# A change to a kernel

A Trainium2 kernel in raw Bass. Each change is traced through the code before it is run; then its result is given, and at the end why.

## The kernel

This version passes the check below.

~~~python
from contextlib import ExitStack
import concourse.bass as bass
from concourse import mybir
P = 128
QUAD = 32
WHOLE = 12
PE_TAKES = {"whole": 1.31, "group": 0.45, "fill": 0.92, "tiles": 0.33, "layer1": 2.6, "layer2": 1.75, "layer3": 0.45}
HANDS_TAKE = {"whole": 1.9, "group": 0.5, "fill": 0.35, "tiles": 0.55, "layer1": 0.6, "layer2": 0.4, "layer3": 0.3}
PACKING = 2.3
HAND_OVER = 0.25
PACK_LATER = 4
LAYERS = ("tiles", "layer1", "layer2", "layer3")
FINAL_MARGIN = 2.5
GATHER = 1.038
FIRST_LANDING = 4.8
FIRST_TABLE, PREPARED = 6.5, 11.2
def landing(count):
    return max(FIRST_LANDING + GATHER * count, 11.0 + 0.83 * count)
def plan_steps(ahead, n_whole, groups, n_chunks, n_fills):
    streams = [
        [("group", n) for n in range(len(groups))],
        [("fill", (c, f)) for c in range(n_chunks) for f in range(n_fills)],
        [(step, n_chunks - 1) for step in LAYERS],
        [(step, c) for c in range(n_chunks - 1) for step in LAYERS],
        [("whole", (k, h)) for k in range(n_whole) for h in range(2)],
    ]
    gathers = [sum(end - first for _, first, end in groups[:n + 1]) for n in range(len(groups))]
    never = float("inf")
    now, hands = 0.0, PREPARED
    done = {}
    prepared = {(k, h): FIRST_TABLE + (PREPARED - FIRST_TABLE) * k / (ahead - 1) for k in range(ahead) for h in range(2)}
    plan, banks, half_done, to_pack = [], [], False, None
    def ready(step, x):
        if step == "group":
            return never if half_done else landing(gathers[x])
        if step == "whole":
            return prepared[x]
        bank_free = done[banks[-2]] if step in ("fill", "tiles") and len(banks) > 1 else 0.0
        if step == "fill":
            needed = [("group", n) for n, (c, _, _) in enumerate(groups) if c == x[0]]
            if x[0] > 0:
                needed.append(("whole", (n_whole - 1, 1)))
        elif step == "tiles":
            needed = [("pack", x)] + [("layer1", x - 1)] * (x > 0)
        else:
            n = LAYERS.index(step)
            needed = [(LAYERS[n - 1], x)] + [(after, x - 1) for after in LAYERS[n + 1:n + 2] if x > 0]
        return max([bank_free] + [done.get(s, never) for s in needed])
    final = landing(gathers[-1]) + FINAL_MARGIN
    def start(stream):
        step, x = stream[0]
        at = max(now, ready(step, x))
        if step in ("layer1", "layer2") and x < n_chunks - 1 and streams[1] and at + PE_TAKES[step] > final:
            return never
        return at
    while any(streams):
        best = min((stream for stream in streams if stream), key=start)
        step, x = best.pop(0)
        now = max(now, ready(step, x)) + PE_TAKES[step]
        if step == "whole":
            half_done = x[1] == 0
            done[step, x] = now + HAND_OVER + HANDS_TAKE["group"]
            if x[0] + ahead < n_whole:
                hands += HANDS_TAKE[step]
                prepared[x[0] + ahead, x[1]] = hands + HAND_OVER
        else:
            free = now if step == "group" else max(now, hands)
            done[step, x] = free + HANDS_TAKE[step] + 2 * HAND_OVER
            if step != "group":
                hands = free + HANDS_TAKE[step] + HAND_OVER
        if step in ("fill", "tiles"):
            banks.append((step, x))
        plan.append((step, x, round(now, 1)))
        if step == "fill" and x[1] == n_fills - 1:
            to_pack = (x[0], len(plan) + PACK_LATER * (x[0] == 0))
        if to_pack and len(plan) >= to_pack[1]:
            c = to_pack[0]
            plan.append(("pack", c, round(hands, 1)))
            hands = max(hands, done["fill", (c, n_fills - 1)]) + PACKING
            done["pack", c] = hands + HAND_OVER
            to_pack = None
    return [(step, x) for step, x, _ in plan], plan
def slot_order(row_counts):
    small = sorted(range(len(row_counts)), key=lambda f: (row_counts[f], f))[:WHOLE]
    return sorted(small) + [f for f in range(len(row_counts)) if f not in small]
def pair_places(n_slots, at):
    places = []
    for j in range(1, n_slots, 2):
        places.append((j, at, j + 1))
        at += 2 * (j + 1)
    return places, at
def dlrm_tower_kernel(nc, dense, ids, ids_whole, tables, w1, b1, w2, b2, w3, out):
    F32, F32R, I32 = mybir.dt.float32, mybir.dt.float32r, mybir.dt.int32
    ALU, ACT = mybir.AluOpType, mybir.ActivationFunctionType
    NF = len(tables)
    NG = NF - WHOLE
    B, NDENSE = dense.shape
    H1, H2 = w2.shape
    CHUNKS = B // P
    T1, T2 = H1 // P, H2 // P
    SQ = P // QUAD
    NQ = P // SQ
    TG = 4
    GROUPS = [(c, first, min(first + TG, NF)) for c in range(CHUNKS)
              for first in range(WHOLE if c else 0, NF, TG)]
    B1 = B - P
    ROWBUFS = 2
    TABLEBUFS = 5
    PARTBUFS = 3
    AHEAD = PARTBUFS - 1
    FILLG = 8
    FILLS = NQ // FILLG
    TROWS = tables[0].shape[0]
    BLOCKS = -(-TROWS // P)
    TP = TROWS // BLOCKS
    assert all(t.shape[0] == TROWS for t in tables[:WHOLE]) and TP * BLOCKS == TROWS
    PLACES, NPACKED = pair_places(NF, NDENSE)
    KT = -(-NPACKED // P)
    KSIZE = [min(P, NPACKED - k * P) for k in range(KT)]
    HALF = T1 // 2
    assert HALF == T2 == 2 and NF <= QUAD and NF % 2 == 1
    ACT_BLOCKS = 2
    DVE_BLOCKS = BLOCKS - ACT_BLOCKS
    HALVES = [list(range(h * DVE_BLOCKS // 2, (h + 1) * DVE_BLOCKS // 2)) + [DVE_BLOCKS + h] for h in range(2)]
    assert ACT_BLOCKS == 2 and DVE_BLOCKS % 2 == 0
    plan = plan_steps(AHEAD, WHOLE, GROUPS, CHUNKS, FILLS)[0]
    turns = [(step, x[0] if step == "whole" else x) for step, x in plan
             if step == "group" or step == "whole" and x[1] == 1]
    def groups_of(c):
        return [n for n in range(len(GROUPS)) if GROUPS[n][0] == c]
    turn_at = {t: n for n, t in enumerate(turns)}
    fills = [(step, x) for step, x in plan if step in ("fill", "tiles")]
    fill_at = {t: n for n, t in enumerate(fills)}
    with ExitStack() as ctx:
        def sb(name, shape, dt=F32):
            return ctx.enter_context(nc.sbuf_tensor(name, shape, dt))
        def psum(name, shape):
            return ctx.enter_context(nc.psum_tensor(name, shape, F32))
        def sem(name):
            return ctx.enter_context(nc.semaphore(name))
        ids_sb = sb("ids_sb", [P, NF + (CHUNKS - 1) * NG], I32)
        ident = sb("ident", [P, P])
        rows = sb("rows", [P, ROWBUFS, NF, P])
        rows_t = sb("rows_t", [P, CHUNKS, P, NF])
        ids_wide = sb("ids_wide", [TP, TABLEBUFS, B1], I32)
        row_no = sb("row_no", [TP, BLOCKS])
        minus_row_no = sb("minus_row_no", [TP, BLOCKS])
        distance = sb("distance", [TP, ACT_BLOCKS, B1])
        table_sb = sb("table_sb", [TP, TABLEBUFS, BLOCKS * P])
        table_hi = sb("table_hi", [TP, PARTBUFS, BLOCKS * P], F32R)
        table_lo = sb("table_lo", [TP, PARTBUFS, BLOCKS * P], F32R)
        onehot = sb("onehot", [TP, PARTBUFS, BLOCKS, B1], F32R)
        prods = sb("prods", [P, NF, NQ])
        packed = sb("packed", [P, CHUNKS, NPACKED])
        packed_t = sb("packed_t", [P, KT, P])
        w1_sb = sb("w1_sb", [P, KT, H1])
        w2_sb = sb("w2_sb", [P, T1, H2])
        w3_sb = sb("w3_sb", [P, T2])
        b1_sb = sb("b1_sb", [P, T1])
        b2_sb = sb("b2_sb", [P, T2])
        h1_sb = sb("h1_sb", [P, T1, P])
        h2_sb = sb("h2_sb", [P, T2, P])
        y_sb = sb("y_sb", [1, B])
        turned_ps = [psum(f"turned_ps{i}", [P, TG, P]) for i in range(2)]
        ids_ps = [psum(f"ids_ps{i}", [P, B]) for i in range(2)]
        SPLIT_J = 11
        DVE_PLACES = [x for x in PLACES if x[0] < SPLIT_J]
        ACT_PLACES = [x for x in PLACES if x[0] >= SPLIT_J]
        prod_ps = [psum(f"prod_ps{i}", [P, 4, P]) for i in range(2)]
        mlp_ps = [psum("mlp_ps_dve", [P, 4, P]), psum("mlp_ps_act", [P, 4, P])]
        row_ps = ids_ps[0][0:TP, 0:BLOCKS]
        def flip_ps(c, i):
            return mlp_ps[i][:].rearrange("p a b -> p (a b)") if c == 0 else ids_ps[i][:]
        def mlp_bank(c, i):
            return turned_ps[i] if c == CHUNKS - 1 else mlp_ps[i]
        def h1_ps(c, t):
            return mlp_bank(c, t // HALF)[:, t % HALF, :]
        def h2_ps(c, u):
            return mlp_bank(c, u)[:, HALF, :]
        def y_ps(c):
            return mlp_bank(c, 0)[0:1, HALF + 1, :]
        ids_in = sem("ids_in")
        ids_wide_in = [sem(f"ids_wide_in{k}") for k in range(WHOLE)]
        table_in = [sem(f"table_in{k}") for k in range(WHOLE)]
        layer_in = sem("layer_in")
        ident_zero = sem("ident_zero")
        ident_ready = sem("ident_ready")
        row_no_ready = sem("row_no_ready")
        minus_row_no_ready = sem("minus_row_no_ready")
        pads_ready = sem("pads_ready")
        gathered = [sem(f"gathered_c{c}_s{first}") for c, first, _ in GROUPS]
        rows_placed = sem("rows_placed")
        hi_made = sem("hi_made")
        lo_made = sem("lo_made")
        distance_made = sem("distance_made")
        dve_onehot = sem("dve_onehot")
        act_onehot = sem("act_onehot")
        product_done = sem("product_done")
        turned = sem("turned")
        act_turned = sem("act_turned")
        dve_turned = sem("dve_turned")
        filled = sem("filled")
        dve_fill = sem("dve_fill")
        act_fill = sem("act_fill")
        flipped = sem("flipped")
        dve_packed = sem("dve_packed")
        act_packed = sem("act_packed")
        tiles_copied = sem("tiles_copied")
        layer1 = sem("layer1")
        dve_h1 = sem("dve_h1")
        act_h1 = sem("act_h1")
        layer2 = sem("layer2")
        dve_h2 = sem("dve_h2")
        act_h2 = sem("act_h2")
        layer3 = sem("layer3")
        y_copied = sem("y_copied")
        y_out = sem("y_out")
        LAYER_IN = 16 * 6
        def wait(eng, semaphore, value):
            if value > 0:
                eng.wait_ge(semaphore, value)
        def bank(step, x):
            return prod_ps[fill_at[step, x] % 2]
        def fill_bank(x):
            return bank("fill", x)[:].rearrange("p a b -> p (a b)")[:, 0:FILLG * QUAD].rearrange(
                "p (m j) -> p m j", j=QUAD)
        def dve_turns(n):
            return n > turn_at["whole", WHOLE - 1] and n % 2 == 1
        def wait_turns(eng, n):
            by_dve = sum(dve_turns(i) for i in range(n + 1))
            eng.wait_ge(act_turned, n + 1 - by_dve)
            wait(eng, dve_turned, by_dve)
        def copy_group(copy, n):
            c, first, end = GROUPS[n]
            return copy(rows_t[:, c, :, first:end],
                        turned_ps[turn_at["group", n] % 2][:, 0:end - first, :].rearrange("d f b -> d b f"))
        def bank_free(eng, step, x):
            n = fill_at[step, x] - 2
            if n >= 0:
                before, y = fills[n]
                if before == "tiles":
                    eng.wait_ge(tiles_copied, y + 1)
                else:
                    eng.wait_ge((dve_fill, act_fill)[y[1] % 2], FILLS // 2 * y[0] + y[1] // 2 + 1)
        block = ctx.enter_context(nc.Block())
        @block.sync
        def _(sp):
            sp.dma_start(ids_sb[:], ids).then_inc(ids_in, 16)
            for k in range(WHOLE):
                if k >= TABLEBUFS:
                    sp.wait_ge(lo_made, k - TABLEBUFS + 1)
                    sp.wait_ge(dve_onehot, 2 * (k - TABLEBUFS + 1))
                    sp.wait_ge(distance_made, ACT_BLOCKS * (k - TABLEBUFS + 1))
                sp.dma_start(ids_wide[:, k % TABLEBUFS, :],
                             ids_whole[k:k + 1, :].to_broadcast([TP, B1])).then_inc(ids_wide_in[k], 16)
                sp.dma_start(table_sb[:, k % TABLEBUFS, :],
                             tables[k].rearrange("(p b) d -> p (b d)", b=BLOCKS)).then_inc(table_in[k], 16)
                if k == 7:
                    sp.dma_start(w1_sb[:], w1.rearrange("(k p) n -> p k n", p=P)).then_inc(layer_in, 16)
                    sp.dma_start(w2_sb[:], w2.rearrange("(t p) n -> p t n", p=P)).then_inc(layer_in, 16)
                    sp.dma_start(w3_sb[:], w3).then_inc(layer_in, 16)
                    sp.dma_start(b1_sb[:], b1).then_inc(layer_in, 16)
                    sp.dma_start(b2_sb[:], b2).then_inc(layer_in, 16)
                    sp.dma_start(packed[:, :, 0:NDENSE],
                                 dense.rearrange("(c p) k -> p c k", p=P)).then_inc(layer_in, 16)
            sp.wait_ge(y_copied, CHUNKS)
            sp.dma_start(out.rearrange("(a b) o -> a (b o)", a=1), y_sb[:]).then_inc(y_out, 16)
            sp.wait_ge(y_out, 16)
        @block.gpsimd
        def _(pool):
            nc.gpsimd.iota(row_no[:], pattern=[[1, BLOCKS]], base=0, channel_multiplier=BLOCKS,
                           allow_small_or_imprecise_dtypes=True).then_inc(row_no_ready, 1)
            nc.gpsimd.memset(ident[:], 0.0).then_inc(ident_zero, 1)
            pool.wait_ge(ident_zero, 1)
            nc.gpsimd.affine_select(out=ident[:], in_=ident[:], compare_op=ALU.not_equal, fill=1.0, base=0,
                                    pattern=[[-1, P]], channel_multiplier=1).then_inc(ident_ready, 1)
            pool.wait_ge(ids_in, 16)
            column = 0
            for n, (c, first, end) in enumerate(GROUPS):
                if c >= ROWBUFS:
                    pool.wait_ge(turned, 1 + max(m for m, (c1, first1, _) in enumerate(GROUPS)
                                                 if c1 == c - ROWBUFS and first1 < end))
                for slot in range(first, end):
                    nc.gpsimd.indirect_dma_start(
                        out=rows[:, c % ROWBUFS, slot, :], out_offset=None, in_=tables[slot][:, :],
                        in_offset=bass.IndirectOffsetOnAxis(ap=ids_sb[:, column:column + 1], axis=0)
                    ).then_inc(gathered[n], 16)
                    column += 1
        @block.tensor
        def _(pe):
            def turn_bank(n):
                if n >= 2:
                    wait_turns(pe, n - 2)
                return turned_ps[n % 2]
            def whole(x):
                k, h = x
                ps = turn_bank(turn_at["whole", k])
                for part, made in ((table_hi, hi_made), (table_lo, lo_made)):
                    pe.wait_ge(made, k + 1)
                    for b in HALVES[h]:
                        if part is table_hi:
                            if b < DVE_BLOCKS:
                                pe.wait_ge(dve_onehot, 2 * k + h + 1)
                            else:
                                pe.wait_ge(act_onehot, k + 1)
                        last = nc.tensor.matmul(
                            ps[:].rearrange("d a b -> d (a b)")[:, 0:B1],
                            part[:, k % PARTBUFS, b * P:(b + 1) * P], onehot[:, k % PARTBUFS, b, :],
                            start=(b == HALVES[0][0] and part is table_hi),
                            stop=(b == HALVES[1][-1] and part is table_lo))
                last.then_inc(product_done, 1)
            def group(n):
                c, first, end = GROUPS[n]
                ps = turn_bank(turn_at["group", n])
                pe.wait_ge(gathered[n], 16 * (end - first))
                for slot in range(first, end):
                    last = nc.tensor.transpose(ps[:, slot - first, :], rows[:, c % ROWBUFS, slot, :], ident[:])
                last.then_inc(turned, 1)
            def fill(x):
                c, f = x
                if f == 0:
                    needed = [turn_at["group", n] for n in groups_of(c)]
                    if c > 0:
                        needed.append(turn_at["whole", WHOLE - 1])
                    wait_turns(pe, max(needed))
                bank_free(pe, "fill", x)
                for k in range(FILLG):
                    m = FILLG * f + k
                    for s in range(SQ):
                        sample = rows_t[:, c, SQ * m + s, :]
                        last = nc.tensor.matmul(fill_bank(x)[QUAD * s:QUAD * s + NF - 1, k, 1:NF],
                                                sample[:, 0:NF - 1], sample[:, 1:NF], start=True, stop=True)
                last.then_inc(filled, 1)
            def tiles(c):
                bank_free(pe, "tiles", c)
                pe.wait_ge(dve_packed, c + 1)
                pe.wait_ge(act_packed, c + 1)
                if c == 0:
                    pe.wait_ge(layer_in, LAYER_IN)
                for k in range(KT):
                    last = nc.tensor.transpose(bank("tiles", c)[0:KSIZE[k], k, :],
                                               packed[:, c, k * P:k * P + KSIZE[k]], ident[:])
                last.then_inc(filled, 1)
            def layer1_(c):
                if c < CHUNKS - 1:
                    wait(pe, act_h2, c)
                    wait(pe, y_copied, c)
                else:
                    wait_turns(pe, len(turns) - 1)
                pe.wait_ge(tiles_copied, c + 1)
                for t in range(T1):
                    for k in range(KT):
                        last = nc.tensor.matmul(h1_ps(c, t), w1_sb[0:KSIZE[k], k, t * P:(t + 1) * P],
                                                packed_t[0:KSIZE[k], k, :], start=(k == 0), stop=(k == KT - 1))
                    if t % HALF == HALF - 1:
                        last.then_inc(layer1, 1)
            def layer2_(c):
                pe.wait_ge(dve_h1, HALF * (c + 1))
                for u in range(T2):
                    for t in range(T1):
                        if u == 0 and t >= HALF:
                            pe.wait_ge(act_h1, HALF * c + t - HALF + 1)
                        last = nc.tensor.matmul(h2_ps(c, u), w2_sb[:, t, u * P:(u + 1) * P], h1_sb[:, t, :],
                                                start=(t == 0), stop=(t == T1 - 1))
                    last.then_inc(layer2, 1)
            def layer3_(c):
                pe.wait_ge(dve_h2, c + 1)
                pe.wait_ge(act_h2, c + 1)
                for u in range(T2):
                    last = nc.tensor.matmul(y_ps(c), w3_sb[:, u:u + 1], h2_sb[:, u, :],
                                            start=(u == 0), stop=(u == T2 - 1))
                last.then_inc(layer3, 1)
            pe.wait_ge(ident_ready, 1)
            pe.wait_ge(pads_ready, 2)
            steps = {"whole": whole, "group": group, "fill": fill, "tiles": tiles,
                     "layer1": layer1_, "layer2": layer2_, "layer3": layer3_}
            for step, x in plan:
                if step in steps:
                    steps[step](x)
        def copy_fill(copy, x):
            samples = slice(x[1] * FILLG, (x[1] + 1) * FILLG)
            return copy(prods[:, 1:NF, samples].rearrange("p j m -> p m j"), fill_bank(x)[:, :, 1:NF])
        def copy_pairs(copy, c, i, j, at, width):
            first = QUAD * (j - (1, SPLIT_J)[i])
            return copy(packed[:, c, at:at + 2 * width].rearrange("p (a i) -> p a i", a=2),
                        flip_ps(c, i)[:, first:first + 2 * QUAD].rearrange("p (j i) -> p j i", i=QUAD)[:, :, 0:width])
        @block.vector
        def _(dve):
            def fill(x):
                c, f = x
                if f == 0:
                    wait(dve, flipped, 2 * c)
                if f % 2 == 0:
                    dve.wait_ge(filled, fill_at["fill", x] + 1)
                    copy_fill(nc.vector.tensor_copy, x).then_inc(dve_fill, 1)
            def group(n):
                if dve_turns(turn_at["group", n]):
                    dve.wait_ge(turned, n + 1)
                    copy_group(nc.vector.tensor_copy, n).then_inc(dve_turned, 1)
            def flip(c, i, first, end):
                at = QUAD * (first - (1, SPLIT_J)[i])
                nc.vector.transpose(flip_ps(c, i)[:, at:at + QUAD * (end - first)],
                                    prods[:, first:end, :].rearrange("p j m -> p (j m)")).then_inc(flipped, 1)
            def pack(c):
                dve.wait_ge(dve_fill, FILLS // 2 * (c + 1))
                dve.wait_ge(act_fill, FILLS // 2 * (c + 1))
                if c == 1:
                    dve.wait_ge(dve_onehot, 2 * WHOLE)
                elif c > 1:
                    dve.wait_ge(act_packed, c)
                    dve.wait_ge(dve_packed, c)
                flip(c, 1, SPLIT_J, NF)
                flip(c, 0, 1, SPLIT_J)
                dve.wait_ge(flipped, 2 * c + 2)
                for place in DVE_PLACES:
                    last = copy_pairs(nc.vector.tensor_copy, c, 0, *place)
                last.then_inc(dve_packed, 1)
            def layer1_(c):
                wait(dve, layer2, 2 * c)
                dve.wait_ge(layer1, 2 * c + 1)
                for t in range(HALF):
                    nc.vector.tensor_scalar(h1_sb[:, t, :], h1_ps(c, t), b1_sb[:, t:t + 1], 0.0,
                                            ALU.add, ALU.max).then_inc(dve_h1, 1)
            def layer2_(c):
                wait(dve, layer3, c)
                dve.wait_ge(layer2, T2 * c + 1)
                nc.vector.tensor_scalar(h2_sb[:, 0, :], h2_ps(c, 0), b2_sb[:, 0:1], 0.0,
                                        ALU.add, ALU.max).then_inc(dve_h2, 1)
            def layer3_(c):
                dve.wait_ge(layer3, c + 1)
                nc.vector.tensor_copy(y_sb[:, c * P:(c + 1) * P], y_ps(c)).then_inc(y_copied, 1)
            for ps in prod_ps:
                nc.vector.memset(ps[:], 0.0).then_inc(pads_ready, 1)
            dve.wait_ge(row_no_ready, 1)
            nc.vector.tensor_copy(row_ps, row_no[:]).then_inc(rows_placed, 1)
            dve.wait_ge(rows_placed, 1)
            def rest(k):
                dve.wait_ge(hi_made, k + 1)
                dve.wait_ge(table_in[k], 16)
                wait(dve, product_done, 2 * (k - PARTBUFS + 1))
                nc.vector.tensor_tensor(table_lo[:, k % PARTBUFS, :], table_sb[:, k % TABLEBUFS, :],
                                        table_hi[:, k % PARTBUFS, :].bitcast(F32), ALU.subtract).then_inc(lo_made, 1)
            def onehots(k, h):
                dve.wait_ge(ids_wide_in[k], 16)
                blocks = HALVES[h][:-1]
                shape = [TP, len(blocks), B1]
                nc.vector.tensor_tensor(
                    onehot[:, k % PARTBUFS, blocks[0]:blocks[-1] + 1, :],
                    ids_wide[:, k % TABLEBUFS, :].unsqueeze(1).to_broadcast(shape),
                    row_ps[:, blocks[0]:blocks[-1] + 1].unsqueeze(2).to_broadcast(shape),
                    ALU.is_equal).then_inc(dve_onehot, 1)
            def whole(x):
                k, h = x[0] + AHEAD, x[1]
                if k < WHOLE:
                    if h == 0:
                        rest(k)
                    onehots(k, h)
            for k in range(AHEAD):
                onehots(k, 0)
                onehots(k, 1)
                rest(k)
            steps = {"whole": whole, "group": group, "fill": fill, "pack": pack,
                     "layer1": layer1_, "layer2": layer2_, "layer3": layer3_}
            for step, x in plan:
                if (step, x) == ("fill", (0, 0)):
                    dve.wait_ge(layer_in, LAYER_IN)
                if step in steps:
                    steps[step](x)
        @block.scalar
        def _(act):
            def whole(x):
                k, h = x
                if h == 0 and k + AHEAD < WHOLE:
                    split(k + AHEAD)
                    distances(k + AHEAD)
                elif k + AHEAD < WHOLE:
                    onehots(k + AHEAD)
                if h == 1:
                    act.wait_ge(product_done, 2 * (k + 1))
                    nc.scalar.copy(rows_t[:, 1:, :, k].rearrange("d c b -> d (c b)"),
                                   turned_ps[turn_at["whole", k] % 2][:].rearrange("d a b -> d (a b)")[:, 0:B1]
                                   ).then_inc(act_turned, 1)
            def group(n):
                if not dve_turns(turn_at["group", n]):
                    act.wait_ge(turned, n + 1)
                    copy_group(nc.scalar.copy, n).then_inc(act_turned, 1)
            def split(k):
                act.wait_ge(table_in[k], 16)
                wait(act, product_done, 2 * (k - PARTBUFS + 1))
                nc.scalar.copy(table_hi[:, k % PARTBUFS, :], table_sb[:, k % TABLEBUFS, :]).then_inc(hi_made, 1)
            def distances(k):
                act.wait_ge(ids_wide_in[k], 16)
                wait(act, act_onehot, k)
                for i in range(ACT_BLOCKS):
                    b = DVE_BLOCKS + i
                    nc.scalar.activation(distance[:, i, :], ids_wide[:, k % TABLEBUFS, :], ACT.Abs,
                                         bias=minus_row_no[:, b:b + 1]).then_inc(distance_made, 1)
            def onehots(k):
                act.wait_ge(distance_made, ACT_BLOCKS * (k + 1))
                nc.scalar.activation(onehot[:, k % PARTBUFS, DVE_BLOCKS:BLOCKS, :], distance[:], ACT.Relu,
                                     bias=1.0, scale=-1.0).then_inc(act_onehot, 1)
            def fill(x):
                c, f = x
                if f == 0:
                    wait(act, flipped, 2 * c)
                if f % 2 == 1:
                    act.wait_ge(filled, fill_at["fill", x] + 1)
                    copy_fill(nc.scalar.copy, x).then_inc(act_fill, 1)
            def pack(c):
                act.wait_ge(flipped, 2 * c + 1)
                for place in ACT_PLACES:
                    last = copy_pairs(nc.scalar.copy, c, 1, *place)
                last.then_inc(act_packed, 1)
            def tiles(c):
                wait(act, layer1, 2 * c)
                act.wait_ge(filled, fill_at["tiles", c] + 1)
                for k in range(KT):
                    last = nc.scalar.copy(packed_t[0:KSIZE[k], k, :], bank("tiles", c)[0:KSIZE[k], k, :])
                last.then_inc(tiles_copied, 1)
            def layer1_(c):
                wait(act, layer2, 2 * c)
                act.wait_ge(layer1, 2 * c + 2)
                for t in range(HALF, T1):
                    nc.scalar.activation(h1_sb[:, t, :], h1_ps(c, t), ACT.Relu,
                                         bias=b1_sb[:, t:t + 1]).then_inc(act_h1, 1)
            def layer2_(c):
                wait(act, layer3, c)
                act.wait_ge(layer2, T2 * c + 2)
                nc.scalar.activation(h2_sb[:, 1, :], h2_ps(c, 1), ACT.Relu, bias=b2_sb[:, 1:2]).then_inc(act_h2, 1)
            act.wait_ge(row_no_ready, 1)
            nc.scalar.activation(minus_row_no[:], row_no[:], ACT.Identity, scale=-1.0).then_inc(minus_row_no_ready, 1)
            act.wait_ge(minus_row_no_ready, 1)
            for k in range(AHEAD):
                distances(k)
                split(k)
                onehots(k)
            steps = {"whole": whole, "group": group, "fill": fill, "pack": pack, "tiles": tiles,
                     "layer1": layer1_, "layer2": layer2_}
            for n, (step, x) in enumerate(plan):
                if step == "fill" and x == (0, 0):
                    act.wait_ge(layer_in, LAYER_IN)
                if step in steps:
                    steps[step](x)
def kernel(**inputs):
    import numpy as np
    import concourse.bacc as bacc
    from concourse.bass_utils import run_bass_kernel_spmd
    a = {k: np.asarray(v) for k, v in inputs.items()}
    B, NF = a["ids"].shape
    order = slot_order([a[f"tbl_{f}"].shape[0] for f in range(NF)])
    ids = a["ids"][:, order].reshape(B // P, P // QUAD, QUAD, NF).transpose(0, 2, 1, 3).reshape(B // P, P, NF)
    n_dense = a["dense_ctx"].shape[1]
    places, n_packed = pair_places(NF, n_dense)
    n_rows = a["W_top1"].shape[0]
    w1 = np.zeros((-(-n_packed // P) * P, a["W_top1"].shape[1]), a["W_top1"].dtype)
    for first, at, width in places:
        for j in (first, first + 1):
            for i in range(j):
                lo, hi = sorted((order[i], order[j]))
                w1[at + (j - first) * width + i] = a["W_top1"][hi * (hi - 1) // 2 + lo]
    w1[:n_dense] = a["W_top1"][n_rows - n_dense:]
    arrays = {
        "dense": a["dense_ctx"],
        "ids": np.ascontiguousarray(np.concatenate([ids[0]] + [ids[c][:, WHOLE:] for c in range(1, B // P)], axis=1)),
        "ids_whole": np.ascontiguousarray(ids[1:, :, :WHOLE].transpose(2, 0, 1).reshape(WHOLE, B - P)),
        "w1": w1, "w2": a["W_top2"],
        "w3": np.ascontiguousarray(a["W_top3"].reshape(-1, P).T),
        "b1": np.ascontiguousarray(a["b_top1"].reshape(-1, P).T),
        "b2": np.ascontiguousarray(a["b_top2"].reshape(-1, P).T),
        **{f"tbl_{f}": a[f"tbl_{f}"] for f in range(NF)},
    }
    nc = bacc.Bacc("TRN2", target_bir_lowering=False, num_devices=1)
    ap = {k: nc.dram_tensor(f"in_{k}", v.shape, mybir.dt.from_np(v.dtype), kind="ExternalInput").ap()
          for k, v in arrays.items()}
    out = nc.dram_tensor("out_y", (B, 1), mybir.dt.float32, kind="ExternalOutput").ap()
    dlrm_tower_kernel(nc, ap["dense"], ap["ids"], ap["ids_whole"], [ap[f"tbl_{f}"] for f in order],
                      ap["w1"], ap["b1"], ap["w2"], ap["b2"], ap["w3"], out)
    r = run_bass_kernel_spmd(nc, [{f"in_{k}": v for k, v in arrays.items()}], core_ids=[0])
    return r.results[0]["out_y"]
~~~

## The check

Each version is built for the chip and then run in the instruction-level simulator with its race detector on. The run must end, and the outputs must be finite and agree with the reference within bounds. A version can fail by a data race, a semaphore race, a deadlock, NaN or inf, wrong values, a read of memory that it has not written, or a refusal by the build. The simulator fills memory that was never written with NaN and refuses most reads of bytes that still belong to an earlier tile.

## Change 1, to the kernel above

~~~diff
--- before.py
+++ after.py
@@ -3,7 +3,7 @@
 from concourse import mybir
 P = 128
 QUAD = 32
-WHOLE = 12
+WHOLE = 11
 PE_TAKES = {"whole": 1.31, "group": 0.45, "fill": 0.92, "tiles": 0.33, "layer1": 2.6, "layer2": 1.75, "layer3": 0.45}
 HANDS_TAKE = {"whole": 1.9, "group": 0.5, "fill": 0.35, "tiles": 0.55, "layer1": 0.6, "layer2": 0.4, "layer3": 0.3}
 PACKING = 2.3
~~~

### Trace

1. The diff has one hunk: `WHOLE` 12 → 11. It alters the split in `slot_order`, `GROUPS` of chunks above 0, `NG`, `ids_sb` width, the semaphores `ids_wide_in`, `table_in` and `gathered`, the `w1` row order and, through `plan_steps(AHEAD, WHOLE, ...)`, the issue order on PE, DVE and ACT. No buffer changes slot count.

2. Shapes. `NF` and `B` are not printed. `flip(c, 1, SPLIT_J, NF)` fills 32*(NF-11) columns of a 512-column bank, so NF ≤ 27, and NF is odd. `ids_ps` [P,B] in one bank gives B ≤ 512. The numbers below take 27 and 512. Groups of chunk 1 become 11-15, 15-19, 19-23, 23-27, four full groups. `ids_sb` goes from 72 to 75 columns, 12 bytes more per partition.

3. Do host and kernel still agree on columns? `ids` concatenates `[:, WHOLE:]` per chunk and `column` advances in `GROUPS` order: 27+3*16=75. `w1` uses the same `order`. These match.

4. Is `rows` reused too early with groups starting at 11? For c=2, end=15, the groups of chunk 0 with first1<15 are 0,4,8,12, so the wait is `turned` ≥ 4, which covers slots up to 15. For c=3 it matches chunk 1's own groups. Closed by `first1 < end`.

5. `if k == 7` still fires in `range(11)`. It needs lo_made 3 and dve_onehot 6, both from whole 0, which precedes fill (0,0).

6. Which orders must the plan keep? DVE `fill` with f==0 runs `wait(dve, flipped, 2 * c)`. Only DVE's own `flip`, inside `pack`, increments `flipped`. So pack 0 must precede fill (1,0). Yet `plan_steps` delays pack 0 by `PACK_LATER` = 4 entries, and fill's `needed` names only groups and the last whole. Does anything keep fill (1,0) out of those four entries?

7. Run the planner. Group landings: 14.32, 17.64, 20.96, 24.28, 27.6, 30.92, 33.41, then 36.98, 41.13, 45.28, 49.43. Wholes 0 and 1 end at 13.82; each popped half with a successor adds 1.9 to `hands`. The order continues as whole 2, g0, whole 3, g1, whole 4, g2, g3, whole 5, g4, whole 6, g5, whole 7 (ends 35.56), g6 (36.01, done 37.01), whole (8,0) to 37.46, with hands 43.5 and (10,0) prepared at 43.75.

8. `half_done` bars groups, so fill (0,0) runs to 38.38 (done 44.35, hands 44.1) and fill (0,1) to 39.30 (done 44.95, hands 44.7). Whole (8,1) ends 40.61, hands 46.6, (10,1) prepared 46.85. g7 41.06, whole (9,0) 42.37, (9,1) 43.68 (9+2=11 is no longer below n_whole, so no hands cost), g8 44.13, whole (10,0) 45.44. Fill (0,2) ends 46.36 (done 47.45), fill (0,3) ends 47.28. Pack 0 is now due when four more entries exist.

9. Entry 1: whole (10,1), ends 48.59, done 49.34. Entry 2: g9, 49.04. Entry 3: g10, starts 49.43, ends 49.88, done 50.88. The whole stream is empty. g11 is ready at 53.59; tiles 0 needs pack 0 and is `never`. Fill (1,0) has its groups at 50.88, the last whole at 49.34 and its bank at 47.45: it starts at 50.88 and is entry 4. The pack test follows the append, so pack 0 lands behind fill (1,0).

10. Does this tracing fit the passing kernel? With 12, (9,0) and (9,1) still cost hands, and whole 11 remains. After fill (0,3) come whole (10,1), g9, g10 (lands 48.40) and whole (11,0): four entries, then pack 0, and only later fill (1,0). The old order holds by one entry.

11. Consequence. DVE reaches fill (1,0) and waits for `flipped` ≥ 2 while the count is 0; pack 0 sits later in its own stream. ACT waits likewise with `wait(act, flipped, 2 * c)`. GpSimd increments nothing here, and PE cannot either. PE later stalls on `dve_packed`/`act_packed` or on fill-copy counts, and SP on `y_copied`.

12. Other places: `dve_turns`, `wait_turns` and `bank_free` are computed from the plan, so bank parity follows it. The last chunk's MLP in `turned_ps` still waits for all turns. No earlier unordered access appears.

13. Forecast: the wait of DVE on its own later flip holds on every engine schedule. The remaining doubt is the unprinted NF, on which the one-entry margin depends. The run is expected to hang.

Verdict before the run: it deadlocks (chance of passing: 8 in 100).

### Result

The version deadlocked.

~~~text
DeadlockException: Deadlock detected!
simulate(): machine quiescent with 40 timeline(s) still parked — deadlock:
  Core 0: DVE waits for an instruction of its own.
  Core 0: DVE is stuck at I-1570 (EventSemaphore, just before kernel.py:382): flipped (Sem161) is 0 and must be >= 2. DVE I-1574 (StreamTranspose, kernel.py:402) would add 1, but comes 3 instructions after this wait, on the same engine; 7 more instructions
~~~

## Trying a fix

Steps 9 and 11 found it: DVE stops at I-1570 for `flipped` >= 2 at 0, and its own I-1574, the flip of pack 0, comes later. The planner must keep every fill of the next chunk behind a pack still owed; shortening `PACK_LATER` would only move the margin.

~~~diff
--- before.py
+++ after.py
@@ -34,4 +34,6 @@
         if step == "group":
             return never if half_done else landing(gathers[x])
+        if step == "fill" and to_pack:
+            return never
         if step == "whole":
             return prepared[x]
~~~

While `to_pack` is set, only fill (1,0) can head the fill stream, and it is now `never`. Group 11, ready at 53.59, becomes the fourth entry; pack 0 follows, then fill (1,0). Eight groups remain, so the planner cannot starve. Bank parity and the counts follow the new plan, and each step still waits on earlier entries. The remaining risk is a later fault hidden by this hang; `WHOLE` stays 11. Chance of passing: 90 in 100.

The patched version passed the check.

The run confirms that holding fill (1,0) back removes the hang; the patched version was not run on a chip. The patch cures the fault: `WHOLE` stays 11, and PE gives up running fill (1,0) ahead of group 11. "would only move the margin" is false of zero: `PACK_LATER = 0` queues pack 0 right after fill (0,3) at any `WHOLE`. "Eight groups remain", group 11 as the fourth entry and 53.59 rest on step 2's assumed sizes.

## Why change 1 failed

An engine cannot pass a wait that only its own later instruction can satisfy; the rule comes from the code and the message. In the 12-table kernel the planner's `needed` omitted the previous pack too, and those lines were protected only by the entries that happened to come first. A chip would be harmed too: the Trainium skill's hang guide lists unsatisfiable semaphore waits as a cause of hangs. No chip run is shown.

The trace in hindsight. The forecast was right. Steps 6 and 9 decided it, and both hold against the message.

Step 2's NF = 27 and B = 512 were assumptions, since neither is printed; the timings of steps 7 to 10 rest on them. The failing run settles the order of fill (1,0) and pack 0, and the patched version's pass shows that this order was the fault; neither settles those times. One count was false: step 10's "one entry", repeated in step 13. With step 2's assumed sizes, the planner at `WHOLE = 12` emits whole (11,1) (ends 52.11, done 52.86) and g11 (lands 52.55) after pack 0. Fill (1,0), which needs the last whole, comes only then, as the seventh entry after fill (0,3), pack 0 not counted, so two entries lie between pack 0 and it, and the old order holds by two entries. The slip does not touch the forecast.

To carry over. When a constant feeds a planner that orders several engines' streams, replay the planner. Where an engine awaits a semaphore that only its own steps increment, check that enough of those steps are emitted earlier in that engine's stream. Where another engine increments it, check that the two engines' waits do not close a circle. Look first at waits that the planner's dependency list omits.
